# A change to a kernel

A Trainium2 kernel in Tile for eight cores. Each change is traced through the code before it is run; then its result is given, and at the end why.

## The inputs

From the reference program:

~~~python
kernel_name = 'mk_decoder_postln_d1_seqx_r8_4dee4f'
_drawn_inputs = setup_float32
~~~

## The kernel

This version passes the check below.

~~~python
import math
import concourse.bass as bass
import concourse.tile as tile
from concourse import mybir
ACT = mybir.ActivationFunctionType
OP = mybir.AluOpType
AX = mybir.AxisListType
F32 = mybir.dt.float32
F16 = mybir.dt.float16
BF = mybir.dt.bfloat16
E = mybir.EngineType
U32 = mybir.dt.uint32
I32 = mybir.dt.int32
SHARD = ("core_a", "core_b", "hbm")
MAGIC = 12582912.0
TWO_PI = 6.283185
T = 128
def input_shard_spec():
    return {
        "x": (SHARD, None, None),
        "ctx_768": (SHARD, None, None),
        "L0_ffn_W1": (SHARD, None, None),
        "L0_ffn_b1": (SHARD, None),
        "L0_ffn_W2": (SHARD, None, None),
    }
def bcast(ap, parts):
    return ap.unsqueeze(0).broadcast_to([parts] + list(ap.shape))
def kernel(tc: tile.TileContext, ins: dict, outs: list) -> None:
    nc = tc.nc
    V, S, G, PE, SY = nc.vector, nc.scalar, nc.gpsimd, nc.tensor, nc.sync
    ins = {k: v[tuple(slice(None) for _ in v.shape)] for k, v in ins.items()}
    A = {k[8:]: v for k, v in ins.items() if k.startswith("L0_attn_")}
    X = {k[9:]: v for k, v in ins.items() if k.startswith("L0_xattn_")}
    Fn = {k[7:]: v for k, v in ins.items() if k.startswith("L0_ffn_")}
    x_in, ctx_in, out = ins["x"], ins["ctx_768"], outs[0][:, :, :]
    groups = [list(range(8))]
    with (
        tc.tile_pool(name="sb", bufs=1) as sb,
        tc.tile_pool(name="ps", bufs=5, space=bass.MemoryType.PSUM) as psf,
        tc.tile_pool(name="psb", bufs=3, space=bass.MemoryType.PSUM) as psb,
        tc.manual_schedule(engines={E.PE, E.Activation, E.DVE, E.SP}),
    ):
        def st(shape, dt, name):
            return sb.tile(shape, dt, name=name)
        def pt(shape, dt, name):
            return psf.tile(shape, dt, name=name, tag="f")
        def pb(shape, dt, name):
            return psb.tile(shape, dt, name=name, tag="b")
        cw = st([128, 4, 288], BF, "cw")
        SY.dma_start(out=cw[:], in_=bcast(A["conv_w"].rearrange("j o c -> j (o c)"), 128))
        w_in = st([128, 288], BF, "w_in")
        S.dma_start(out=w_in[:], in_=A["in_proj_w"])
        S.preload_act_table_set("natural_log_exp_and_others")
        x_bf = st([56, 2, 128], BF, "x_bf")
        SY.dma_start(out=x_bf[:], in_=x_in.rearrange("b l d -> l b d"))
        ssc = st([T, 32], BF, "ssc")
        SY.dma_start(out=ssc[:], in_=bcast(A["score_scale"], T))
        cb = st([1, 288], BF, "cb")
        SY.dma_start(out=cb[:], in_=A["conv_b"].unsqueeze(0))
        th = st([T, 512], BF, "th")
        SY.dma_start(out=th[:], in_=bcast(A["theta"].flatten(), T))
        dl = st([T, 3], BF, "dl")
        SY.dma_start(out=dl[:], in_=bcast(A["deriv_logits"], T))
        w1 = st([128, 4, 128], BF, "w1")
        ctr = st([125, 2, 12, 96], BF, "ctr")
        SY.dma_start(out=ctr[:].rearrange("p b c d -> p b (c d)"), in_=ctx_in.rearrange("b (p c) d -> p b (c d)", c=12))
        SY.dma_start(out=w1[:], in_=Fn["W1"].rearrange("e (p c) d -> p (e c) d", c=4))
        b1 = st([128, 4], BF, "b1")
        SY.dma_start(out=b1[:], in_=Fn["b1"].rearrange("e (p c) -> p (e c)", c=4))
        wq = st([128, 128], BF, "wq")
        SY.dma_start(out=wq[:], in_=X["Wq"])
        wk = st([96, 128], BF, "wk")
        SY.dma_start(out=wk[:], in_=X["Wk"])
        wo = st([128, 128], BF, "wo")
        SY.dma_start(out=wo[:], in_=A["out_proj_w"])
        w2 = st([128, 512], BF, "w2")
        SY.dma_start(out=w2[:], in_=Fn["W2"].rearrange("e d f -> d (e f)"))
        bq = st([128, 1], BF, "bq")
        SY.dma_start(out=bq[:], in_=X["bq"].unsqueeze(1))
        wv = st([96, 128], BF, "wv")
        SY.dma_start(out=wv[:], in_=X["Wv"])
        bvb = st([T, 128], BF, "bvb")
        SY.dma_start(out=bvb[:], in_=bcast(X["bv"], T))
        wr = st([8, 128], BF, "wr")
        SY.dma_start(out=wr[:], in_=Fn["Wr"])
        br = st([T, 8], BF, "br")
        SY.dma_start(out=br[:], in_=bcast(Fn["br"], T))
        b2 = st([8, 128], BF, "b2")
        SY.dma_start(out=b2[:], in_=Fn["b2"])
        gam = st([T, 128], BF, "gam")
        SY.dma_start(out=gam[:], in_=bcast(Fn["gamma"], T))
        bet = st([T, 128], BF, "bet")
        SY.dma_start(out=bet[:], in_=bcast(Fn["beta"], T))
        idb = st([128, 128], BF, "idb")
        V.memset(idb[:], 1.0)
        G.affine_select(out=idb[:], in_=idb[:], pattern=[[1, 128]], compare_op=OP.is_equal,
                        fill=0.0, base=0, channel_multiplier=-1)
        par = st([T, 1], I32, "par")
        G.iota(par[:], pattern=[[0, 1]], base=0, channel_multiplier=1)
        sl = st([T, 32], BF, "sl")
        G.dma_start(out=sl[:, 0:28], in_=bcast(A["decay_slopes"], T))
        G.dma_start(out=sl[:, 28:32], in_=bcast(A["anchor_slopes"], T))
        wri = st([4, 2, 16], BF, "wri")
        nsb = st([4, 2, 4], BF, "nsb")
        x2b = st([T, 128], BF, "x2b")
        V.memset(x2b[:, 127:128], 1.0)
        xT = st([128, 131], BF, "xT")
        V.memset(xT[:], 0.0)
        ones = st([1, 128], BF, "ones")
        V.memset(ones[:], 1.0)
        epst = st([128, 1], F32, "epst")
        V.memset(epst[:], 1e-5)
        hpi = st([T, 1], F32, "hpi")
        V.memset(hpi[:], math.pi / 2)
        lnb = st([128, 1], F32, "lnb")
        V.memset(lnb[:], -10.0 * math.log(2.0))
        tri = st([T, T], BF, "tri")
        V.memset(tri[:], 1.0)
        blk = st([128, 32, 4], BF, "blk")
        V.memset(blk[:], 1.0)
        pos0 = st([T, 1], I32, "pos0")
        V.tensor_scalar(pos0[:], par[:], 63, None, OP.bitwise_and)
        npos = st([T, 32], F32, "npos")
        V.tensor_scalar(npos[:, 0:28], pos0[:].broadcast_to([T, 28]), 55.0, -55.0, OP.min, OP.add)
        V.tensor_scalar(npos[:, 28:32], pos0[:].broadcast_to([T, 4]), 55.0, -1.0, OP.min, OP.mult)
        G.affine_select(out=tri[:], in_=tri[:], pattern=[[1, T]], compare_op=OP.is_ge,
                        fill=0.0, base=0, channel_multiplier=-1)
        G.memset(tri[0:64, 64:128], 0.0)
        wjg = st([128, 4, 128], BF, "wjg")
        G.tensor_tensor(wjg[:], w_in[:, 128:256].unsqueeze(1).broadcast_to([128, 4, 128]), cw[:, :, 128:256], OP.mult)
        for r, k in enumerate(("W_re", "W_im")):
            G.dma_start(out=wri[:, r], in_=A[k].rearrange("(h m) o -> h (m o)", h=4))
        G.dma_start(out=nsb[:], in_=A["norm_scale"].rearrange("(r h m) -> h r m", r=2, h=4))
        pwx = st([T, 32, 4], BF, "pwx")
        pw = st([T, 32], F32, "pw")
        w1m = st([128, 4, 128], BF, "w1m")
        p_xT = pt([128, 2, 64], BF, "p_xT")
        for b in range(2):
            PE.transpose(p_xT[:, b, 0:56], x_bf[:, b], idb[0:56, 0:56])
        wjx = st([128, 4, 128], BF, "wjx")
        wjs = st([128, 4, 32], BF, "wjs")
        V.tensor_tensor(wjs[:], w_in[:, 256:288].unsqueeze(1).broadcast_to([128, 4, 32]), cw[:, :, 256:288], OP.mult)
        V.tensor_tensor(wjx[:], w_in[:, 0:128].unsqueeze(1).broadcast_to([128, 4, 128]), cw[:, :, 0:128], OP.mult)
        V.tensor_copy(xT[:, 3:131].rearrange("d (b l) -> d b l", b=2)[:, :, 0:56], p_xT[:, :, 0:56])
        p_sr = pb([T, 32], F32, "p_sr")
        p_x = pt([T, 128], F32, "p_x")
        p_g = pt([128, T], F32, "p_g")
        for j in range(4):
            PE.matmul(p_sr[:], xT[:, j:j + T], wjs[:, j], start=j == 0, stop=False)
        PE.matmul(p_sr[:], ones[:], cb[:, 256:288], start=False, stop=True)
        for j in range(4):
            PE.matmul(p_x[:], xT[:, j:j + T], wjx[:, j], start=j == 0, stop=False)
        PE.matmul(p_x[:], ones[:], cb[:, 0:128], start=False, stop=True)
        xv = p_x[:]
        na = st([T, 32], F32, "na")
        V.scalar_tensor_tensor(na[:], sl[:], -1.0, sl[:], OP.mult, OP.min)
        spe = st([T, 32], F32, "spe")
        S.activation(spe[:], na[:], ACT.Exp)
        spl = st([T, 32], F32, "spl")
        S.activation(spl[:], spe[:], ACT.Ln, bias=1.0)
        dmx = st([T, 1], F32, "dmx")
        V.tensor_reduce(dmx[:], dl[:], AX.X, OP.max, negate=True)
        s1 = st([T, 32], F32, "s1")
        V.tensor_tensor(s1[:], p_sr[:], ssc[:], OP.mult)
        sp = st([T, 32], F32, "sp")
        V.scalar_tensor_tensor(sp[:], sl[:], 0.0, spl[:], OP.max, OP.add)
        s2 = st([T, 32], F32, "s2")
        V.tensor_scalar(s2[:], s1[:], 20.0, -20.0, OP.min, OP.max)
        dec = st([T, 32], F32, "dec")
        V.tensor_tensor(dec[:], sp[:], npos[:], OP.mult)
        arg = st([T, 32], F32, "arg")
        V.tensor_tensor(arg[:], dec[:], s2[:], OP.add)
        de = st([T, 3], F32, "de")
        dsum = st([T, 1], F32, "dsum")
        S.activation(de[:], dl[:], ACT.Exp, bias=dmx[:], accum_out=dsum[:])
        S.activation(pw[:], arg[:], ACT.Exp)
        S.preload_act_table_set("silu_and_others")
        G.tensor_copy(pwx[:], pw[:].unsqueeze(2).broadcast_to([T, 32, 4]))
        ph = st([T, 4, 128], F32, "ph")
        rr = st([T, 4, 128], F32, "rr")
        uu = st([T, 4, 128], F16, "uu")
        ua = st([T, 4, 128], F16, "ua")
        sc = st([T, 2, 2, 2, 128], BF, "sc")
        rem = st([T, 2, 4, 128], BF, "rem")
        thv = th[:].rearrange("t (k m) -> t m k", m=4)
        for h in range(2):
            hs = slice(2 * h, 2 * h + 2)
            V.scalar_tensor_tensor(ph[:, hs], xv.unsqueeze(1).broadcast_to([T, 2, 128]), 1.0 / (2 * math.pi), thv[:, hs], OP.mult, OP.mult)
        for h in range(2):
            hs = slice(2 * h, 2 * h + 2)
            V.tensor_scalar(rr[:, hs], ph[:, hs], MAGIC, MAGIC, OP.add, OP.subtract)
        V.tensor_tensor(uu[:, 0:2], ph[:, 0:2], rr[:, 0:2], OP.subtract)
        V.tensor_scalar(ua[:, 0:2].bitcast(mybir.dt.int16), uu[:, 0:2].bitcast(mybir.dt.int16), 0x7FFF, None, OP.bitwise_and)
        V.tensor_tensor(uu[:, 2:4], ph[:, 2:4], rr[:, 2:4], OP.subtract)
        V.tensor_scalar(ua[:, 2:4].bitcast(mybir.dt.int16), uu[:, 2:4].bitcast(mybir.dt.int16), 0x7FFF, None, OP.bitwise_and)
        for h in range(2):
            hs = slice(2 * h, 2 * h + 2)
            S.activation(sc[:, h, 1], uu[:, hs], ACT.Sin, scale=TWO_PI)
            S.activation(sc[:, h, 0], ua[:, hs], ACT.Sin, scale=-TWO_PI, bias=hpi[:])
        pl = st([T, 128], F32, "pl")
        V.tensor_scalar(pl[:], xv, de[:, 2:3], de[:, 1:2], OP.mult, OP.subtract)
        pl2 = st([T, 128], F32, "pl2")
        V.tensor_tensor(pl2[:], pl[:], xv, OP.mult)
        pp = st([T, 128], BF, "pp")
        V.scalar_tensor_tensor(pp[:].rearrange("t (k h) -> t k h", h=4), pl2[:].rearrange("t (k h) -> t k h", h=4),
                               de[:, 0:1], pw[:].unsqueeze(2).broadcast_to([T, 32, 4]), OP.subtract, OP.mult)
        p_den = pt([128, T], F32, "p_den")
        PE.matmul(p_den[:], pwx[:].rearrange("t k h -> t (k h)"), tri[:], start=True, stop=True)
        dn = st([128, T], F32, "dn")
        V.tensor_scalar(dn[:], p_den[:], 1e-4, dsum[:], OP.max, OP.mult)
        dn3 = st([128, T], F32, "dn3")
        V.scalar_tensor_tensor(dn3[:], dn[:], 32e-5, dn[:], OP.mult, OP.mult)
        for j in range(4):
            PE.matmul(p_g[:], wjg[:, j], xT[:, j:j + T], start=j == 0, stop=False)
        PE.matmul(p_g[:], cb[:, 128:256], ones[:], start=False, stop=True)
        gt = st([128, T], F32, "gt")
        S.activation(gt[:], p_g[:], ACT.Silu)
        S.preload_act_table_set("natural_log_exp_and_others")
        wns4 = st([4, 8, 4], BF, "wns4")
        G.tensor_tensor(wns4[:], wri[:].rearrange("p r (m o) -> p (r m) o", o=4),
                        nsb[:].rearrange("p r m -> p (r m)").unsqueeze(2).broadcast_to([4, 8, 4]), OP.mult)
        sel = st([4, 32, 4], BF, "sel")
        G.tensor_scalar(sel[:], idb[0:4, 0:4].unsqueeze(1).broadcast_to([4, 32, 4]), -1.0, None, OP.mult)
        G.affine_select(out=blk[:], in_=blk[:], pattern=[[-4, 32], [0, 4]], compare_op=OP.is_ge,
                        fill=0.0, base=0, channel_multiplier=1)
        G.affine_select(out=blk[:], in_=blk[:], pattern=[[4, 32], [0, 4]], compare_op=OP.is_ge,
                        fill=0.0, base=3, channel_multiplier=-1)
        idf = st([128, 128], F32, "idf")
        G.tensor_copy(idf[:], idb[:])
        G.tensor_tensor(w1m[:], w1[:], w1[:, :, 127:128].broadcast_to([128, 4, 128]), OP.subtract)
        G.tensor_copy(w1m[:, :, 127], b1[:])
        cen = st([128, 128], BF, "cen")
        G.tensor_scalar(cen[:], idb[:], -1.0 / 128, None, OP.add)
        bqx = st([128, 128], BF, "bqx")
        G.tensor_copy(bqx[:], bq[:].broadcast_to([128, 128]))
        iot = st([T, 8], F32, "iot")
        G.iota(iot[:], pattern=[[1, 8]], base=0, channel_multiplier=0, allow_small_or_imprecise_dtypes=True)
        p_wn = pb([128, 32], F32, "p_wn")
        PE.matmul(p_wn[:], sel[:].rearrange("p k h -> p (k h)"), wns4[:].rearrange("p r o -> p (r o)"), start=True, stop=True)
        wns = st([128, 8, 4], BF, "wns")
        V.tensor_copy(wns[:].rearrange("p r o -> p (r o)"), p_wn[:])
        bd = st([128, 8, 32, 4], BF, "bd")
        for r in range(2):
            G.tensor_tensor(bd[:, 4 * r:4 * r + 4], blk[:].unsqueeze(1).broadcast_to([128, 4, 32, 4]),
                            wns[:, 4 * r:4 * r + 4].unsqueeze(2).broadcast_to([128, 4, 32, 4]), OP.mult)
        ctxT = st([96, 3, 2, 4, 125], BF, "ctxT")
        def ctx_tr(i):
            p = pb([96, 2, 4, 128], BF, f"p_t{i}")
            for b in range(2):
                for c in range(4):
                    PE.transpose(p[:, b, c, 0:125], ctr[:, b, 4 * i + c], idb[0:125, 0:125])
            return p
        p_t0 = ctx_tr(0)
        for h in range(2):
            V.tensor_tensor(rem[:, h], sc[:, h].rearrange("t r m k -> t (r m) k"), pp[:].unsqueeze(1).broadcast_to([T, 4, 128]), OP.mult)
        num = st([128, 2, 4, T], BF, "num")
        sq = st([128, 2, 4, T], BF, "sq")
        p_n = []
        for h in range(2):
            p = pt([128, 4, T], F32, f"p_n{h}")
            for m in range(4):
                PE.matmul(p[:, m], rem[:, h, m], tri[:], start=True, stop=True)
            p_n.append(p)
        scl = 1.0 / math.sqrt(128.0)
        p_w3 = pb([128, 3, 128], F32, "p_w3")
        PE.matmul(p_w3[:, 0], wq[:], cen[:], start=True, stop=True)
        PE.matmul(p_w3[:, 1], wo[:], idb[:], start=True, stop=True)
        PE.matmul(p_w3[:, 2, 0:96], wk[:], idb[0:96, 0:96], start=True, stop=True)
        w3 = st([128, 3, 128], BF, "w3")
        wqT, woT, wkT = w3[:, 0], w3[:, 1], w3[:, 2, 0:96]
        V.tensor_copy(num[:, 0], p_n[0][:])
        S.copy(w3[:].rearrange("p a b -> p (a b)")[:, 0:352], p_w3[:].rearrange("p a b -> p (a b)")[:, 0:352])
        V.tensor_copy(num[:, 1], p_n[1][:])
        p_a = pb([128, 96], F32, "p_a")
        PE.matmul(p_a[:], wqT, wkT, start=True, stop=True)
        S.activation(sq[:, 0], p_n[0][:], ACT.Square)
        V.tensor_tensor(sq[:, 1], num[:, 1], num[:, 1], OP.mult)
        wa = st([128, 96], BF, "wa")
        S.copy(wa[:], p_a[:])
        cwo = st([128, 2, 96], BF, "cwo")
        p_b = pb([128, 2, 96], F32, "p_b")
        p_y = pt([128, T], F32, "p_y")
        p_ms = pt([128, T], F32, "p_ms")
        blkf = blk[:].rearrange("p k o -> p (k o)")
        order = [(h, r, m) for h in range(2) for r in range(2) for m in range(2)]
        PE.matmul(p_ms[:], idf[:], dn3[:], start=True, stop=False)
        for n, (h, r, m) in enumerate(order[:4]):
            PE.matmul(p_ms[:], blkf, sq[:, h, 2 * r + m], start=False, stop=False)
        PE.matmul(p_b[:, 0], woT, wa[:], start=True, stop=True)
        PE.matmul(p_b[:, 1], bqx[:], wkT, start=True, stop=True)
        for n, (h, r, m) in enumerate(order[4:]):
            PE.matmul(p_ms[:], blkf, sq[:, h, 2 * r + m], start=False, stop=n == 3)
        for n, (h, r, m) in enumerate(order):
            PE.matmul(p_y[:], bd[:, 4 * r + 2 * h + m].rearrange("p k o -> p (k o)"), num[:, h, 2 * r + m], start=n == 0, stop=n == 7)
        V.tensor_copy(cwo[:], p_b[:])
        lv = st([128, T], F32, "lv")
        S.activation(lv[:], p_ms[:], ACT.Ln, scale=2.0 ** -25)
        gr = st([128, T], F32, "gr")
        S.activation(gr[:], lv[:], ACT.Exp, scale=-0.5, bias=lnb[:])
        yg0 = st([128, T], F32, "yg0")
        V.tensor_tensor(yg0[:], p_y[:], gt[:], OP.mult)
        yg = st([128, T], BF, "yg")
        V.tensor_tensor(yg[:], yg0[:], gr[:], OP.mult)
        wrT = st([128, 8], F32, "wrT")
        xTv = xT[:, 3:131]
        p_o = pt([T, 128], F32, "p_o")
        PE.matmul(p_o[:], xTv, idb[:], start=True, stop=False)
        p_q = pt([96, T], F32, "p_q")
        PE.matmul(p_q[:], wa[:], xTv, start=True, stop=False)
        V.tensor_copy(ctxT[:, 0], p_t0[:, :, :, 0:125])
        p_wr = pb([128, 8], BF, "p_wr")
        PE.transpose(p_wr[:], wr[:], idb[0:8, 0:8])
        V.tensor_copy(wrT[:], p_wr[:])
        p_w = pb([128, 8, 128], BF, "p_w")
        for c in range(4):
            PE.transpose(p_w[:, c], w1m[:, c], idb[:])
            PE.transpose(p_w[:, 4 + c], w2[:, c::4], idb[:])
        PE.matmul(p_o[:], yg[:], wo[:], start=False, stop=True)
        PE.matmul(p_q[:], cwo[:, 0], yg[:], start=False, stop=False)
        cnt = [0]
        def stats(src, mid=None):
            i = cnt[0] = cnt[0] + 1
            bs = st([T, 6], F32, f"bs{i}")
            V.bn_stats(bs[:], src)
            mv = st([T, 2], F32, f"mv{i}")
            V.bn_aggr(mv[:], bs[:])
            l = st([T, 1], F32, f"ll{i}")
            S.activation(l[:], mv[:, 1:2], ACT.Ln, bias=epst[:])
            return mv, l
        def rstd(l):
            rs = st([T, 1], F32, f"rs{cnt[0]}")
            S.activation(rs[:], l[:], ACT.Exp, scale=-0.5)
            return rs
        mv1, l1 = stats(p_o[:])
        wsh = st([128, 8, 128], BF, "wsh")
        sd1 = st([T, 1], F32, "sd1")
        S.activation(sd1[:], l1[:], ACT.Exp, scale=0.5)
        rs1 = rstd(l1)
        zc = st([T, 96], BF, "zc")
        V.tensor_scalar(zc[:], cwo[:, 1], sd1[:], None, OP.mult)
        p_t1 = ctx_tr(1)
        PE.matmul(p_q[:], zc[:], idb[:], start=False, stop=True)
        S.copy(wsh[:], p_w[:])
        qk = st([96, T], BF, "qk")
        V.tensor_scalar(qk[:], p_q[:], scl, None, OP.mult)
        wall = st([128, 8, 8, 128], BF, "wall")
        with tc.collective(replica_groups=groups, shared_outs=[wall[:]], sems=1) as cc:
            (recv,) = cc.sems
            inc = cc.remote_dma_broadcast_einops(wall[:].rearrange("p e c f -> p e (c f)"), wsh[:].rearrange("p c f -> p (c f)"),
                                                 remote_sem=recv, repeat="R p f -> S p R f")
            cc.wait_inc(recv, inc, acquire=[wall[:]])
        nm = st([T, 3], F32, "nm")
        nb = st([T, 3], F32, "nb")
        ssum = st([T, 3], F32, "ssum")
        ex = st([T, 12, 125], BF, "ex")
        exT = st([125, 12, T], BF, "exT")
        octT = st([96, 3, T], BF, "octT")
        x1 = st([T, 128], F32, "x1")
        x1v = st([T, 128], F32, "x1v")
        p_O = []
        p_s = []
        def scores(i):
            p = pt([T, 500], F32, f"p_s{i}")
            for b in range(2):
                PE.matmul(p[64 * b:64 * b + 64], qk[:, 64 * b:64 * b + 64], ctxT[:, i, b].rearrange("d c p -> d (c p)"), start=True, stop=True)
            p_s.append(p)
        def smax(i):
            V.tensor_reduce(nm[:, i:i + 1], p_s[i][:], AX.X, OP.max, negate=True)
            if i == 0:
                V.tensor_tensor(nb[:, 0:1], nm[:, 0:1], rs1[:], OP.mult)
            else:
                V.scalar_tensor_tensor(nb[:, i:i + 1], nm[:, i:i + 1], rs1[:], nb[:, i - 1:i], OP.mult, OP.min)
        def sexp(i):
            S.activation(ex[:, 4 * i:4 * i + 4].rearrange("q c p -> q (c p)"), p_s[i][:], ACT.Exp, bias=nb[:, i:i + 1],
                         scale=rs1[:], accum_out=ssum[:, i:i + 1])
        p_e = []
        def extr(i):
            p = pb([125, 4, T], BF, f"p_e{i}")
            for c in range(4):
                PE.transpose(p[:, c], ex[:, 4 * i + c], idb[:])
            p_e.append(p)
        p_oc = []
        def pctx(i):
            p = pt([96, T], F32, f"p_oc{i}")
            for b in range(2):
                for c in range(4):
                    PE.matmul(p[:, 64 * b:64 * b + 64], ctr[:, b, 4 * i + c], exT[:, 4 * i + c, 64 * b:64 * b + 64], start=c == 0, stop=c == 3)
            p_oc.append(p)
        def pv(i):
            p = pt([T, 128], F32, f"p_O{i}")
            PE.matmul(p[:], octT[:, i], wv[:], start=True, stop=True)
            p_O.append(p)
        V.tensor_copy(ctxT[:, 1], p_t1[:, :, :, 0:125])
        scores(0)
        p_t2 = ctx_tr(2)
        scores(1)
        smax(0)
        V.tensor_copy(ctxT[:, 2], p_t2[:, :, :, 0:125])
        sexp(0)
        scores(2)
        smax(1)
        sexp(1)
        smax(2)
        sexp(2)
        V.tensor_scalar(x1[:], p_o[:], mv1[:, 0:1], rs1[:], OP.subtract, OP.mult)
        extr(0)
        V.tensor_copy(exT[:, 0:4], p_e[0][:])
        extr(1)
        V.tensor_tensor(x1v[:], x1[:], bvb[:], OP.add)
        pctx(0)
        V.tensor_copy(exT[:, 4:8], p_e[1][:])
        V.tensor_copy(octT[:, 0], p_oc[0][:])
        extr(2)
        pctx(1)
        V.tensor_copy(exT[:, 8:12], p_e[2][:])
        pv(0)
        ff = st([T, 2], F32, "ff")
        S.activation(ff[:], nb[:, 0:2], ACT.Exp, scale=-1.0, bias=nb[:, 2:3])
        S.copy(octT[:, 1], p_oc[1][:])
        pctx(2)
        pv(1)
        sa = st([T, 3], F32, "sa")
        V.scalar_tensor_tensor(sa[:, 0:1], ssum[:, 0:1], ff[:, 0:1], ssum[:, 2:3], OP.mult, OP.add)
        V.scalar_tensor_tensor(sa[:, 1:2], ssum[:, 1:2], ff[:, 1:2], sa[:, 0:1], OP.mult, OP.add)
        V.reciprocal(sa[:, 2:3], sa[:, 1:2])
        fr = st([T, 2], F32, "fr")
        V.tensor_scalar(fr[:], ff[:], sa[:, 2:3], None, OP.mult)
        S.copy(octT[:, 2], p_oc[2][:])
        a0 = st([T, 128], F32, "a0")
        V.scalar_tensor_tensor(a0[:], p_O[0][:], fr[:, 0:1], x1v[:], OP.mult, OP.add)
        a1 = st([T, 128], F32, "a1")
        V.scalar_tensor_tensor(a1[:], p_O[1][:], fr[:, 1:2], a0[:], OP.mult, OP.add)
        pv(2)
        r2 = st([T, 128], F32, "r2")
        V.scalar_tensor_tensor(r2[:], p_O[2][:], sa[:, 2:3], a1[:], OP.mult, OP.add)
        mv2, l2 = stats(r2[:])
        rs2 = rstd(l2)
        V.tensor_scalar(x2b[:, 0:127], r2[:, 0:127], mv2[:, 0:1], rs2[:], OP.subtract, OP.mult)
        x2 = st([T, 128], F32, "x2")
        V.tensor_scalar(x2[:], r2[:], mv2[:, 0:1], rs2[:], OP.subtract, OP.mult)
        xbt = st([T, 128], F32, "xbt")
        G.tensor_tensor(xbt[:], x2[:], bet[:], OP.add)
        p_x2b = pt([128, T], BF, "p_x2b")
        PE.transpose(p_x2b[:], x2b[:], idb[:])
        x2T = st([128, T], BF, "x2T")
        S.copy(x2T[:], p_x2b[:])
        p_x2 = pt([128, T], F32, "p_x2")
        PE.transpose(p_x2[:], x2[:], idf[:])
        x2Tf = st([128, T], F32, "x2Tf")
        V.tensor_copy(x2Tf[:], p_x2[:])
        hT = st([128, 8, 4, T], BF, "hT")
        p_h = [None] * 8
        def first(e):
            p_h[e] = pt([128, 4, T], F32, f"p_h{e}")
            for c in range(4):
                PE.matmul(p_h[e][:, c], wall[:, e, c], x2T[:], start=True, stop=True)
        def relu(e, eng):
            if eng is S:
                S.activation(hT[:, e], p_h[e][:], ACT.Relu)
            else:
                V.tensor_scalar(hT[:, e], p_h[e][:], 0.0, None, OP.max)
        p_oe = [None] * 8
        def second(e):
            p_oe[e] = pb([T, 128], F32, f"p_oe{e}")
            for c in range(4):
                PE.matmul(p_oe[e][:], hT[:, e, c], wall[:, e, 4 + c], start=c == 0, stop=c == 3)
        first(0)
        p_lg = pt([T, 8], F32, "p_lg")
        PE.matmul(p_lg[:], x2Tf[:], wrT[:], start=True, stop=True)
        first(1)
        first(2)
        lg = st([T, 8], F32, "lg")
        V.tensor_tensor(lg[:], p_lg[:], br[:], OP.add)
        mx = st([T, 8], F32, "mx")
        V.max(mx[:], lg[:])
        nm1 = st([T, 1], F32, "nm1")
        V.tensor_scalar(nm1[:], mx[:, 0:1], -1.0, None, OP.mult)
        ix = st([T, 8], U32, "ix")
        V.max_index(ix[:], mx[:], lg[:])
        relu(0, S)
        ew = st([T, 1], F32, "ew")
        S.activation(ew[:], mx[:, 1:2], ACT.Exp, bias=nm1[:])
        relu(1, V)
        ixf = st([T, 2], F32, "ixf")
        V.tensor_copy(ixf[:], ix[:, 0:2])
        ew1 = st([T, 1], F32, "ew1")
        V.tensor_scalar(ew1[:], ew[:], 1.0, None, OP.add)
        tw1 = st([T, 2], F32, "tw1")
        V.reciprocal(tw1[:, 0:1], ew1[:])
        relu(2, S)
        V.tensor_tensor(tw1[:, 1:2], tw1[:, 0:1], ew[:], OP.mult)
        ra = st([T, 8], F32, "ra")
        rb = st([T, 8], F32, "rb")
        rw = st([T, 8], F32, "rw")
        rwb = st([T, 8], BF, "rwb")
        V.tensor_scalar(ra[:], iot[:], ixf[:, 0:1], tw1[:, 0:1], OP.is_equal, OP.mult)
        V.tensor_scalar(rb[:], iot[:], ixf[:, 1:2], tw1[:, 1:2], OP.is_equal, OP.mult)
        V.tensor_tensor(rw[:], ra[:], rb[:], OP.add)
        V.tensor_tensor(rwb[:], ra[:], rb[:], OP.add)
        second(0)
        first(3)
        second(1)
        first(4)
        p_rT = pt([8, T], BF, "p_rT")
        PE.transpose(p_rT[:], rwb[:], idb[:])
        rT = st([8, T], BF, "rT")
        relu(3, S)
        S.copy(rT[:], p_rT[:])
        acc = x2
        def combine(e, acc):
            nacc = st([T, 128], F32, f"acc{e}")
            V.scalar_tensor_tensor(nacc[:], p_oe[e][:], rw[:, e:e + 1], acc[:], OP.mult, OP.add)
            return nacc
        relu(4, V)
        acc = combine(0, acc)
        second(2)
        first(5)
        acc = combine(1, acc)
        relu(5, S)
        acc = combine(2, acc)
        second(3)
        first(6)
        p_b2 = pt([T, 128], F32, "p_b2")
        PE.matmul(p_b2[:], rT[:], b2[:], start=True, stop=True)
        relu(6, S)
        acc = combine(3, acc)
        second(4)
        first(7)
        acc2 = st([T, 128], F32, "accb")
        V.tensor_tensor(acc2[:], p_b2[:], acc[:], OP.add)
        acc = acc2
        relu(7, S)
        second(5)
        acc = combine(4, acc)
        second(6)
        acc = combine(5, acc)
        second(7)
        acc = combine(6, acc)
        acc = combine(7, acc)
        mv3, l3 = stats(acc[:])
        rs3 = rstd(l3)
        y4 = st([T, 128], F32, "y4")
        V.scalar_tensor_tensor(y4[:], acc[:], mv3[:, 0:1], gam[:], OP.subtract, OP.mult)
        y5 = st([T, 128], F32, "y5")
        V.scalar_tensor_tensor(y5[:], y4[:], rs3[:], xbt[:], OP.mult, OP.add)
        mv4, l4 = stats(y5[:])
        rs4 = rstd(l4)
        mine = st([T, 128], BF, "mine")
        V.tensor_scalar(mine[:], y5[:], mv4[:, 0:1], rs4[:], OP.subtract, OP.mult)
        every = st([T, 8, 128], BF, "every")
        with tc.collective(replica_groups=groups, shared_outs=[every[:]], sems=1) as cc:
            (recv,) = cc.sems
            inc = cc.remote_dma_broadcast_einops(every[:], mine[:], remote_sem=recv, repeat="R p f -> S p R f")
            cc.wait_inc(recv, inc, acquire=[every[:]])
        for b in range(2):
            (SY, S)[b].dma_start(out=out.rearrange("(r b) l d -> b l r d", b=2)[b], in_=every[64 * b:64 * b + 56])
~~~

## The check

Each version is built for the chip and then run in the instruction-level simulator with its race detector on. The run must end, and the outputs must be finite and agree with the reference within bounds. A version can fail by a data race, a semaphore race, a deadlock, NaN or inf, wrong values, a read of memory that it has not written, or a refusal by the build. The simulator fills memory that was never written with NaN and refuses most reads of bytes that still belong to an earlier tile. Tile gives a tile its slot at its first write; tiles of one tag take their slots in the order in which the code first writes them, while other ready work may be reordered; a deadlock over slots is found when the kernel is built. The race detector takes semaphore waits and drains, with what follows from them, as order. Queue order serves between TensorE's matmuls and transposes, except in the row-tile case below; on another engine it does not order a compute instruction's write after an earlier compute instruction's read, whatever the distance. It also counts as data races, when nothing orders them, two engines on one PSUM bank and 32-partition quadrant, reads included; two matmuls from different row tiles of one tiling mode into one bank and quadrant; and two Pool instructions in which different Q7 cores both read or both write the same 16 partitions, the cores being counted from each operand's start partition. A wait on an engine's compute instruction covers its earlier compute instructions. Most reads of SBUF or PSUM bytes last written under another tensor's name are refused, padding included.

## Change 1, to the kernel above

~~~diff
--- before.py
+++ after.py
@@ -53,14 +53,13 @@
         S.preload_act_table_set("natural_log_exp_and_others")
         x_bf = st([56, 2, 128], BF, "x_bf")
         SY.dma_start(out=x_bf[:], in_=x_in.rearrange("b l d -> l b d"))
+        sl = st([T, 32], BF, "sl")
+        SY.dma_start(out=sl[:, 0:28], in_=bcast(A["decay_slopes"], T))
+        SY.dma_start(out=sl[:, 28:32], in_=bcast(A["anchor_slopes"], T))
         ssc = st([T, 32], BF, "ssc")
         SY.dma_start(out=ssc[:], in_=bcast(A["score_scale"], T))
-        cb = st([1, 288], BF, "cb")
-        SY.dma_start(out=cb[:], in_=A["conv_b"].unsqueeze(0))
         th = st([T, 512], BF, "th")
         SY.dma_start(out=th[:], in_=bcast(A["theta"].flatten(), T))
-        dl = st([T, 3], BF, "dl")
-        SY.dma_start(out=dl[:], in_=bcast(A["deriv_logits"], T))
         w1 = st([128, 4, 128], BF, "w1")
         ctr = st([125, 2, 12, 96], BF, "ctr")
         SY.dma_start(out=ctr[:].rearrange("p b c d -> p b (c d)"), in_=ctx_in.rearrange("b (p c) d -> p b (c d)", c=12))
@@ -91,15 +90,18 @@
         SY.dma_start(out=gam[:], in_=bcast(Fn["gamma"], T))
         bet = st([T, 128], BF, "bet")
         SY.dma_start(out=bet[:], in_=bcast(Fn["beta"], T))
+        pool_order = tc.manual_schedule(engines={E.Pool})
+        pool_order.__enter__()
         idb = st([128, 128], BF, "idb")
         V.memset(idb[:], 1.0)
         G.affine_select(out=idb[:], in_=idb[:], pattern=[[1, 128]], compare_op=OP.is_equal,
                         fill=0.0, base=0, channel_multiplier=-1)
         par = st([T, 1], I32, "par")
         G.iota(par[:], pattern=[[0, 1]], base=0, channel_multiplier=1)
-        sl = st([T, 32], BF, "sl")
-        G.dma_start(out=sl[:, 0:28], in_=bcast(A["decay_slopes"], T))
-        G.dma_start(out=sl[:, 28:32], in_=bcast(A["anchor_slopes"], T))
+        cb = st([1, 288], BF, "cb")
+        G.dma_start(out=cb[:], in_=A["conv_b"].unsqueeze(0))
+        dl = st([T, 3], BF, "dl")
+        G.dma_start(out=dl[:], in_=bcast(A["deriv_logits"], T))
         wri = st([4, 2, 16], BF, "wri")
         nsb = st([4, 2, 4], BF, "nsb")
         x2b = st([T, 128], BF, "x2b")
@@ -123,16 +125,20 @@
         npos = st([T, 32], F32, "npos")
         V.tensor_scalar(npos[:, 0:28], pos0[:].broadcast_to([T, 28]), 55.0, -55.0, OP.min, OP.add)
         V.tensor_scalar(npos[:, 28:32], pos0[:].broadcast_to([T, 4]), 55.0, -1.0, OP.min, OP.mult)
+        wz = st([128, 128], BF, "wz")
+        V.memset(wz[:], 0.0)
         G.affine_select(out=tri[:], in_=tri[:], pattern=[[1, T]], compare_op=OP.is_ge,
                         fill=0.0, base=0, channel_multiplier=-1)
         G.memset(tri[0:64, 64:128], 0.0)
         wjg = st([128, 4, 128], BF, "wjg")
         G.tensor_tensor(wjg[:], w_in[:, 128:256].unsqueeze(1).broadcast_to([128, 4, 128]), cw[:, :, 128:256], OP.mult)
+        idf = st([128, 128], F32, "idf")
+        cen = st([128, 128], BF, "cen")
+        G.tensor_scalar(cen[:], idb[:], -1.0 / 128, None, OP.add)
         for r, k in enumerate(("W_re", "W_im")):
             G.dma_start(out=wri[:, r], in_=A[k].rearrange("(h m) o -> h (m o)", h=4))
         G.dma_start(out=nsb[:], in_=A["norm_scale"].rearrange("(r h m) -> h r m", r=2, h=4))
         pwx = st([T, 32, 4], BF, "pwx")
-        pw = st([T, 32], F32, "pw")
         w1m = st([128, 4, 128], BF, "w1m")
         p_xT = pt([128, 2, 64], BF, "p_xT")
         for b in range(2):
@@ -142,40 +148,39 @@
         V.tensor_tensor(wjs[:], w_in[:, 256:288].unsqueeze(1).broadcast_to([128, 4, 32]), cw[:, :, 256:288], OP.mult)
         V.tensor_tensor(wjx[:], w_in[:, 0:128].unsqueeze(1).broadcast_to([128, 4, 128]), cw[:, :, 0:128], OP.mult)
         V.tensor_copy(xT[:, 3:131].rearrange("d (b l) -> d b l", b=2)[:, :, 0:56], p_xT[:, :, 0:56])
+        na = st([T, 32], F32, "na")
+        V.scalar_tensor_tensor(na[:], sl[:], -1.0, sl[:], OP.mult, OP.min)
         p_sr = pb([T, 32], F32, "p_sr")
         p_x = pt([T, 128], F32, "p_x")
         p_g = pt([128, T], F32, "p_g")
         for j in range(4):
             PE.matmul(p_sr[:], xT[:, j:j + T], wjs[:, j], start=j == 0, stop=False)
         PE.matmul(p_sr[:], ones[:], cb[:, 256:288], start=False, stop=True)
+        PE.matmul(p_x[:], ones[:], cb[:, 0:128], start=True, stop=False)
         for j in range(4):
-            PE.matmul(p_x[:], xT[:, j:j + T], wjx[:, j], start=j == 0, stop=False)
-        PE.matmul(p_x[:], ones[:], cb[:, 0:128], start=False, stop=True)
+            PE.matmul(p_x[:], xT[:, j:j + T], wjx[:, j], start=False, stop=j == 3)
         xv = p_x[:]
-        na = st([T, 32], F32, "na")
-        V.scalar_tensor_tensor(na[:], sl[:], -1.0, sl[:], OP.mult, OP.min)
         spe = st([T, 32], F32, "spe")
         S.activation(spe[:], na[:], ACT.Exp)
         spl = st([T, 32], F32, "spl")
         S.activation(spl[:], spe[:], ACT.Ln, bias=1.0)
+        sp = st([T, 32], F32, "sp")
+        V.scalar_tensor_tensor(sp[:], sl[:], 0.0, spl[:], OP.max, OP.add)
+        s1 = st([T, 32], F32, "s1")
+        V.tensor_tensor(s1[:], p_sr[:], ssc[:], OP.mult)
+        dec = st([T, 32], F32, "dec")
+        V.tensor_tensor(dec[:], sp[:], npos[:], OP.mult)
+        s2 = st([T, 32], F32, "s2")
+        V.tensor_scalar(s2[:], s1[:], 20.0, -20.0, OP.min, OP.max)
         dmx = st([T, 1], F32, "dmx")
         V.tensor_reduce(dmx[:], dl[:], AX.X, OP.max, negate=True)
-        s1 = st([T, 32], F32, "s1")
-        V.tensor_tensor(s1[:], p_sr[:], ssc[:], OP.mult)
-        sp = st([T, 32], F32, "sp")
-        V.scalar_tensor_tensor(sp[:], sl[:], 0.0, spl[:], OP.max, OP.add)
-        s2 = st([T, 32], F32, "s2")
-        V.tensor_scalar(s2[:], s1[:], 20.0, -20.0, OP.min, OP.max)
-        dec = st([T, 32], F32, "dec")
-        V.tensor_tensor(dec[:], sp[:], npos[:], OP.mult)
         arg = st([T, 32], F32, "arg")
         V.tensor_tensor(arg[:], dec[:], s2[:], OP.add)
         de = st([T, 3], F32, "de")
         dsum = st([T, 1], F32, "dsum")
         S.activation(de[:], dl[:], ACT.Exp, bias=dmx[:], accum_out=dsum[:])
-        S.activation(pw[:], arg[:], ACT.Exp)
+        S.activation(pwx[:], arg[:].unsqueeze(2).broadcast_to([T, 32, 4]), ACT.Exp)
         S.preload_act_table_set("silu_and_others")
-        G.tensor_copy(pwx[:], pw[:].unsqueeze(2).broadcast_to([T, 32, 4]))
         ph = st([T, 4, 128], F32, "ph")
         rr = st([T, 4, 128], F32, "rr")
         uu = st([T, 4, 128], F16, "uu")
@@ -189,33 +194,27 @@
         for h in range(2):
             hs = slice(2 * h, 2 * h + 2)
             V.tensor_scalar(rr[:, hs], ph[:, hs], MAGIC, MAGIC, OP.add, OP.subtract)
+        pl = st([T, 128], F32, "pl")
+        pl2 = st([T, 128], F32, "pl2")
+        pp = st([T, 128], BF, "pp")
         V.tensor_tensor(uu[:, 0:2], ph[:, 0:2], rr[:, 0:2], OP.subtract)
+        V.tensor_scalar(pl[:], xv, de[:, 2:3], de[:, 1:2], OP.mult, OP.subtract)
         V.tensor_scalar(ua[:, 0:2].bitcast(mybir.dt.int16), uu[:, 0:2].bitcast(mybir.dt.int16), 0x7FFF, None, OP.bitwise_and)
         V.tensor_tensor(uu[:, 2:4], ph[:, 2:4], rr[:, 2:4], OP.subtract)
+        V.tensor_tensor(pl2[:], pl[:], xv, OP.mult)
         V.tensor_scalar(ua[:, 2:4].bitcast(mybir.dt.int16), uu[:, 2:4].bitcast(mybir.dt.int16), 0x7FFF, None, OP.bitwise_and)
         for h in range(2):
             hs = slice(2 * h, 2 * h + 2)
             S.activation(sc[:, h, 1], uu[:, hs], ACT.Sin, scale=TWO_PI)
             S.activation(sc[:, h, 0], ua[:, hs], ACT.Sin, scale=-TWO_PI, bias=hpi[:])
-        pl = st([T, 128], F32, "pl")
-        V.tensor_scalar(pl[:], xv, de[:, 2:3], de[:, 1:2], OP.mult, OP.subtract)
-        pl2 = st([T, 128], F32, "pl2")
-        V.tensor_tensor(pl2[:], pl[:], xv, OP.mult)
-        pp = st([T, 128], BF, "pp")
-        V.scalar_tensor_tensor(pp[:].rearrange("t (k h) -> t k h", h=4), pl2[:].rearrange("t (k h) -> t k h", h=4),
-                               de[:, 0:1], pw[:].unsqueeze(2).broadcast_to([T, 32, 4]), OP.subtract, OP.mult)
+        V.scalar_tensor_tensor(pp[:], pl2[:], de[:, 0:1], pwx[:].rearrange("t k h -> t (k h)"), OP.subtract, OP.mult)
         p_den = pt([128, T], F32, "p_den")
         PE.matmul(p_den[:], pwx[:].rearrange("t k h -> t (k h)"), tri[:], start=True, stop=True)
-        dn = st([128, T], F32, "dn")
-        V.tensor_scalar(dn[:], p_den[:], 1e-4, dsum[:], OP.max, OP.mult)
-        dn3 = st([128, T], F32, "dn3")
-        V.scalar_tensor_tensor(dn3[:], dn[:], 32e-5, dn[:], OP.mult, OP.mult)
         for j in range(4):
             PE.matmul(p_g[:], wjg[:, j], xT[:, j:j + T], start=j == 0, stop=False)
         PE.matmul(p_g[:], cb[:, 128:256], ones[:], start=False, stop=True)
         gt = st([128, T], F32, "gt")
         S.activation(gt[:], p_g[:], ACT.Silu)
-        S.preload_act_table_set("natural_log_exp_and_others")
         wns4 = st([4, 8, 4], BF, "wns4")
         G.tensor_tensor(wns4[:], wri[:].rearrange("p r (m o) -> p (r m) o", o=4),
                         nsb[:].rearrange("p r m -> p (r m)").unsqueeze(2).broadcast_to([4, 8, 4]), OP.mult)
@@ -225,16 +224,8 @@
                         fill=0.0, base=0, channel_multiplier=1)
         G.affine_select(out=blk[:], in_=blk[:], pattern=[[4, 32], [0, 4]], compare_op=OP.is_ge,
                         fill=0.0, base=3, channel_multiplier=-1)
-        idf = st([128, 128], F32, "idf")
-        G.tensor_copy(idf[:], idb[:])
-        G.tensor_tensor(w1m[:], w1[:], w1[:, :, 127:128].broadcast_to([128, 4, 128]), OP.subtract)
-        G.tensor_copy(w1m[:, :, 127], b1[:])
-        cen = st([128, 128], BF, "cen")
-        G.tensor_scalar(cen[:], idb[:], -1.0 / 128, None, OP.add)
         bqx = st([128, 128], BF, "bqx")
         G.tensor_copy(bqx[:], bq[:].broadcast_to([128, 128]))
-        iot = st([T, 8], F32, "iot")
-        G.iota(iot[:], pattern=[[1, 8]], base=0, channel_multiplier=0, allow_small_or_imprecise_dtypes=True)
         p_wn = pb([128, 32], F32, "p_wn")
         PE.matmul(p_wn[:], sel[:].rearrange("p k h -> p (k h)"), wns4[:].rearrange("p r o -> p (r o)"), start=True, stop=True)
         wns = st([128, 8, 4], BF, "wns")
@@ -243,6 +234,12 @@
         for r in range(2):
             G.tensor_tensor(bd[:, 4 * r:4 * r + 4], blk[:].unsqueeze(1).broadcast_to([128, 4, 32, 4]),
                             wns[:, 4 * r:4 * r + 4].unsqueeze(2).broadcast_to([128, 4, 32, 4]), OP.mult)
+        G.tensor_copy(idf[:], idb[:])
+        G.tensor_tensor(w1m[:], w1[:], w1[:, :, 127:128].broadcast_to([128, 4, 128]), OP.subtract)
+        G.tensor_copy(w1m[:, :, 127], b1[:])
+        iot = st([T, 8], F32, "iot")
+        G.iota(iot[:], pattern=[[1, 8]], base=0, channel_multiplier=0, allow_small_or_imprecise_dtypes=True)
+        pool_order.__exit__(None, None, None)
         ctxT = st([96, 3, 2, 4, 125], BF, "ctxT")
         def ctx_tr(i):
             p = pb([96, 2, 4, 128], BF, f"p_t{i}")
@@ -250,9 +247,22 @@
                 for c in range(4):
                     PE.transpose(p[:, b, c, 0:125], ctr[:, b, 4 * i + c], idb[0:125, 0:125])
             return p
+        scl = 1.0 / math.sqrt(128.0)
+        p_w3 = pb([128, 3, 128], F32, "p_w3")
+        PE.matmul(p_w3[:, 0], wq[:], cen[:], start=True, stop=True)
+        PE.matmul(p_w3[:, 1], wo[:], idb[:], start=True, stop=True)
+        PE.matmul(p_w3[:, 2, 0:96], wk[:], idb[0:96, 0:96], start=True, stop=True)
+        w3 = st([128, 3, 128], BF, "w3")
+        wqT, woT, wkT = w3[:, 0], w3[:, 1], w3[:, 2, 0:96]
+        S.copy(w3[:].rearrange("p a b -> p (a b)")[:, 0:352], p_w3[:].rearrange("p a b -> p (a b)")[:, 0:352])
+        S.preload_act_table_set("natural_log_exp_and_others")
         p_t0 = ctx_tr(0)
         for h in range(2):
             V.tensor_tensor(rem[:, h], sc[:, h].rearrange("t r m k -> t (r m) k"), pp[:].unsqueeze(1).broadcast_to([T, 4, 128]), OP.mult)
+        dn = st([128, T], F32, "dn")
+        V.tensor_scalar(dn[:], p_den[:], 1e-4, dsum[:], OP.max, OP.mult)
+        dn3 = st([128, T], F32, "dn3")
+        V.scalar_tensor_tensor(dn3[:], dn[:], 32e-5, dn[:], OP.mult, OP.mult)
         num = st([128, 2, 4, T], BF, "num")
         sq = st([128, 2, 4, T], BF, "sq")
         p_n = []
@@ -261,15 +271,7 @@
             for m in range(4):
                 PE.matmul(p[:, m], rem[:, h, m], tri[:], start=True, stop=True)
             p_n.append(p)
-        scl = 1.0 / math.sqrt(128.0)
-        p_w3 = pb([128, 3, 128], F32, "p_w3")
-        PE.matmul(p_w3[:, 0], wq[:], cen[:], start=True, stop=True)
-        PE.matmul(p_w3[:, 1], wo[:], idb[:], start=True, stop=True)
-        PE.matmul(p_w3[:, 2, 0:96], wk[:], idb[0:96, 0:96], start=True, stop=True)
-        w3 = st([128, 3, 128], BF, "w3")
-        wqT, woT, wkT = w3[:, 0], w3[:, 1], w3[:, 2, 0:96]
         V.tensor_copy(num[:, 0], p_n[0][:])
-        S.copy(w3[:].rearrange("p a b -> p (a b)")[:, 0:352], p_w3[:].rearrange("p a b -> p (a b)")[:, 0:352])
         V.tensor_copy(num[:, 1], p_n[1][:])
         p_a = pb([128, 96], F32, "p_a")
         PE.matmul(p_a[:], wqT, wkT, start=True, stop=True)
@@ -293,6 +295,7 @@
         for n, (h, r, m) in enumerate(order):
             PE.matmul(p_y[:], bd[:, 4 * r + 2 * h + m].rearrange("p k o -> p (k o)"), num[:, h, 2 * r + m], start=n == 0, stop=n == 7)
         V.tensor_copy(cwo[:], p_b[:])
+        V.tensor_copy(ctxT[:, 0], p_t0[:, :, :, 0:125])
         lv = st([128, T], F32, "lv")
         S.activation(lv[:], p_ms[:], ACT.Ln, scale=2.0 ** -25)
         gr = st([128, T], F32, "gr")
@@ -307,14 +310,10 @@
         PE.matmul(p_o[:], xTv, idb[:], start=True, stop=False)
         p_q = pt([96, T], F32, "p_q")
         PE.matmul(p_q[:], wa[:], xTv, start=True, stop=False)
-        V.tensor_copy(ctxT[:, 0], p_t0[:, :, :, 0:125])
         p_wr = pb([128, 8], BF, "p_wr")
         PE.transpose(p_wr[:], wr[:], idb[0:8, 0:8])
         V.tensor_copy(wrT[:], p_wr[:])
-        p_w = pb([128, 8, 128], BF, "p_w")
-        for c in range(4):
-            PE.transpose(p_w[:, c], w1m[:, c], idb[:])
-            PE.transpose(p_w[:, 4 + c], w2[:, c::4], idb[:])
+        p_t1 = ctx_tr(1)
         PE.matmul(p_o[:], yg[:], wo[:], start=False, stop=True)
         PE.matmul(p_q[:], cwo[:, 0], yg[:], start=False, stop=False)
         cnt = [0]
@@ -333,22 +332,19 @@
             return rs
         mv1, l1 = stats(p_o[:])
         wsh = st([128, 8, 128], BF, "wsh")
+        V.tensor_copy(ctxT[:, 1], p_t1[:, :, :, 0:125])
         sd1 = st([T, 1], F32, "sd1")
         S.activation(sd1[:], l1[:], ACT.Exp, scale=0.5)
         rs1 = rstd(l1)
         zc = st([T, 96], BF, "zc")
         V.tensor_scalar(zc[:], cwo[:, 1], sd1[:], None, OP.mult)
-        p_t1 = ctx_tr(1)
+        p_t2 = ctx_tr(2)
         PE.matmul(p_q[:], zc[:], idb[:], start=False, stop=True)
-        S.copy(wsh[:], p_w[:])
+        S.copy(ctxT[:, 2], p_t2[:, :, :, 0:125])
         qk = st([96, T], BF, "qk")
         V.tensor_scalar(qk[:], p_q[:], scl, None, OP.mult)
+        p_w = pb([128, 8, 128], BF, "p_w")
         wall = st([128, 8, 8, 128], BF, "wall")
-        with tc.collective(replica_groups=groups, shared_outs=[wall[:]], sems=1) as cc:
-            (recv,) = cc.sems
-            inc = cc.remote_dma_broadcast_einops(wall[:].rearrange("p e c f -> p e (c f)"), wsh[:].rearrange("p c f -> p (c f)"),
-                                                 remote_sem=recv, repeat="R p f -> S p R f")
-            cc.wait_inc(recv, inc, acquire=[wall[:]])
         nm = st([T, 3], F32, "nm")
         nb = st([T, 3], F32, "nb")
         ssum = st([T, 3], F32, "ssum")
@@ -390,14 +386,20 @@
             p = pt([T, 128], F32, f"p_O{i}")
             PE.matmul(p[:], octT[:, i], wv[:], start=True, stop=True)
             p_O.append(p)
-        V.tensor_copy(ctxT[:, 1], p_t1[:, :, :, 0:125])
         scores(0)
-        p_t2 = ctx_tr(2)
         scores(1)
+        scores(2)
         smax(0)
-        V.tensor_copy(ctxT[:, 2], p_t2[:, :, :, 0:125])
+        for c in range(4):
+            PE.transpose(p_w[:, c], w1m[:, c], idb[:])
+            PE.transpose(p_w[:, 4 + c], w2[:, c::4], idb[:])
+        S.copy(wsh[:], p_w[:])
+        with tc.collective(replica_groups=groups, shared_outs=[wall[:]], sems=1) as cc:
+            (recv,) = cc.sems
+            inc = cc.remote_dma_broadcast_einops(wall[:].rearrange("p e c f -> p e (c f)"), wsh[:].rearrange("p c f -> p (c f)"),
+                                                 remote_sem=recv, repeat="R p f -> S p R f")
+            cc.wait_inc(recv, inc, acquire=[wall[:]])
         sexp(0)
-        scores(2)
         smax(1)
         sexp(1)
         smax(2)
@@ -412,7 +414,6 @@
         V.tensor_copy(octT[:, 0], p_oc[0][:])
         extr(2)
         pctx(1)
-        V.tensor_copy(exT[:, 8:12], p_e[2][:])
         pv(0)
         ff = st([T, 2], F32, "ff")
         S.activation(ff[:], nb[:, 0:2], ACT.Exp, scale=-1.0, bias=nb[:, 2:3])
@@ -422,6 +423,7 @@
         sa = st([T, 3], F32, "sa")
         V.scalar_tensor_tensor(sa[:, 0:1], ssum[:, 0:1], ff[:, 0:1], ssum[:, 2:3], OP.mult, OP.add)
         V.scalar_tensor_tensor(sa[:, 1:2], ssum[:, 1:2], ff[:, 1:2], sa[:, 0:1], OP.mult, OP.add)
+        V.tensor_copy(exT[:, 8:12], p_e[2][:])
         V.reciprocal(sa[:, 2:3], sa[:, 1:2])
         fr = st([T, 2], F32, "fr")
         V.tensor_scalar(fr[:], ff[:], sa[:, 2:3], None, OP.mult)
~~~

### Trace

1. The hunks, in order.
 - (a) `sl` loads move from `G` to `SY`; `cb` and `dl` loads move from `SY` to `G`.
 - (b) `pool_order = tc.manual_schedule(engines={E.Pool})` is entered by hand before `idb` and exited after `iot`.
 - (c) New `wz` [128,128] BF with a memset; `cen` moves early; `idf` is named early and written late.
 - (d) `na` moves up; the `p_x` bias matmul now comes first; `sp`, `s1`, `dec`, `s2`, `dmx` are permuted.
 - (e) `pw` is gone; ACT writes `pwx` from a broadcast `arg`; `pp` reads `pwx`.
 - (f) `pl`, `pl2` are interleaved with `uu`, `ua`; `dn`, `dn3` go after `rem`.
 - (g) `p_w3` and its copy move ahead of `p_t0`; the log/exp table preload follows that copy (tag b).
 - (h) The `ctxT` copies move; `p_t1`, `p_t2` come earlier; `ctxT[:, 2]` is copied by ACT.
 - (i) `p_w`, `wsh` and the first collective go after `scores(2)` and `smax(0)`.
 - (j) The `exT[:, 8:12]` copy goes after the second `sa` line.

2. Hunk (a). The Trainium skill's DMA page says a cast needs the GpSimd queue, so the question is whether `sl` on `SY` casts. `sl` is BF. The passing code loads BF tiles on `SY` from `score_scale`, `theta`, `deriv_logits` and others, and `_drawn_inputs = setup_float32` draws all inputs together. Nothing printed gives `decay_slopes` or `anchor_slopes` a dtype of its own. The dtype declaration itself is not printed, so a small risk stays. The two `sl` pieces cover columns 0:28 and 28:32, so all 32 columns are written before `na` reads them. `cb` and `dl` on `G` are plain copies, which SWDGE permits.

3. Hunk (b). Pool's order becomes: `idb`, `par`, DMA `cb`, DMA `dl`, `tri` twice, `wjg`, `cen`, three small DMAs, `wns4`, `sel`, `blk` twice, `bqx`, two `bd`, `idf`, `w1m` twice, `iot`. Can it close a cycle with the other fixed orders?
 - `bd` needs `wns` (DVE), which needs `p_wn` (PE), which needs `sel` and `wns4`, both earlier on Pool.
 - PE reaches `p_wn` after `p_den` (`pwx`, `tri`) and `p_g` (`wjg`, `cb`), all earlier on Pool or from ACT.
 - DVE reaches `wns` after `pp`, which needs ACT's `pwx`. ACT's `pwx` needs `arg` and its earlier `de` needs `dmx`, from `dl`. None waits on Pool work after `bd`.
 - `p_ms` on PE needs `idf`, which follows `bd` on Pool. `bd` needs nothing later than `wns`. No cycle.
 How an inner `manual_schedule` combines with the outer one is not printed. In the region, every Pool operand starts at partition 0, so core k handles the same partitions in each pair; the different-core rule is not met.

4. Hunk (c). `wz` is written by DVE and read by nothing; 256 bytes per partition are added and 128 for `pw` removed, so space is no concern. `cen` reads `idb` after the select that finishes it. `idf` is first read by the `p_ms` matmul, in code after `G.tensor_copy(idf[:], idb[:])`. `w1m` columns are overwritten at 127 by `b1` after the subtraction, as needed. `iot` is written before `ra` reads it.

5. Hunk (d), `p_x`. The bias matmul has `start=True` with `ones` [1,128] and `cb[:, 0:128]`, giving a [128,128] output. It writes all four quadrants and all 128 columns, so its bits cover everything. The four others have `start=False`, and `stop=j == 3` ends the group. The PSUM page says the first matmul clears and the rest add, so the sum is that of before. Does the bias matmul's small K put it against another row tile in a bank? Its operands start at partition 0, so it sits at row position 0, and the K=128 matmuls also start there. Just before it, `p_sr`'s bias writes a b-tag bank, not `p_x`'s. Closed.

6. Hunk (d), vector order. `sp` needs ACT's `spl`, from `spe`, from `na`; `na` is now earlier. `dec` follows `sp` and `npos`; `arg` follows `dec` and `s2`; `s2` follows `s1`. `dmx` precedes ACT's `de`. Every read has its write earlier.

7. Hunk (e). `arg[:].unsqueeze(2).broadcast_to([T, 32, 4])` is a stepped SBUF read with step 0 inside; the output is [T,32,4] BF in SBUF. ACT takes both. The flat index k*4+h of `pwx` matches the `(k h)` view formerly used for `pp`, so shapes and meaning hold. The numerator weight is now rounded to bf16. `p_den` already used the bf16 `pwx`, so numerator and denominator now share one rounding, and `pp` is bf16 anyway. The difference is about 2^-9 relative; not a visible value fault. No other reader of `pw` remains.

8. Hunk (f). `pl` needs `de` from ACT. ACT's queue up to `de` needs `na` and `dmx`, both before on DVE. `pl2` and `pp` follow. `dn` reads `p_den` after `rem`; `rem` needs `sc` from ACT, whose inputs `uu`, `ua` are earlier. `dn3` precedes the `num` copies, while PE needs it only at `p_ms`.

9. Hunk (g). ACT now stops at the `w3` copy until `p_w3`. PE gets there after `p_wn`, needing Pool's `sel`; nothing on that path needs later ACT work. The table switch follows `Silu` and the copy; the ScalarE page says copy is filler in every set. `Square`, `Ln` and `Exp` come after the preload. Columns 0:352 of `p_w3` are exactly 128+128+96, all written.

10. Tag b, three slots. First writes: `p_sr`, `p_wn`, `p_w3`, `p_t0`, `p_a`, `p_b`, `p_wr`, `p_t1`, `p_t2`, `p_w`, `p_e0`...
 - `p_t0` takes `p_sr`'s slot, freed by `s1`.
 - `p_a` takes `p_wn`'s, freed by `wns`; `p_b` takes `p_w3`'s, freed by ACT's copy.
 - `p_wr` takes `p_a`'s (freed by `wa`) or `p_t0`'s, freed by the `ctxT[:, 0]` copy placed right after `cwo`, before `wrT` on DVE.
 - `p_t1` and `p_t2` need `cwo`, `ctxT[:, 0]` or `wrT`; all earlier on DVE than their dependants.
 - `p_w` needs one of `wrT`, the `ctxT[:, 1]` copy or the ACT copy, all before `scores` finish.
 - `p_e0` to `p_e2` need those and `wsh`. `wsh` comes before `sexp(0)` on ACT, and its PE transposes come before `extr(0)`. No cycle.

11. Tag f, five slots. Order: `p_xT`, `p_x`, `p_den`, `p_g`, `p_n0`, `p_n1`, `p_ms`, `p_y`, `p_o`, `p_q`, `p_s0`, `p_s1`, `p_s2`, `p_oc0`. `p_y` is the eighth: `dn`, which frees `p_den`, stands before. With `scores(2)` earlier, the live tiles are `p_o` and three `p_s`; `p_y` is freed by `yg0`, `p_ms` by `lv`, both earlier. `p_oc0` needs a free slot; `p_o` is read last by `x1`, which DVE runs before `exT[:, 0:4]`. Closed.

12. Hunk (h). `S.copy(ctxT[:, 2], p_t2[:, :, :, 0:125])` reads only written columns. Its slice is disjoint from DVE's slices, and `scores(2)` comes after it. ACT reaches it after `rs1`, which needs `p_o`; PE writes `p_t2` without needing ACT beyond that. `zc` on DVE waits on `sd1`, before it on ACT.

13. Hunk (i). `p_w` receives indices 0..3 and 4..7, so all eight are written before `wsh`. The collective reads `wsh` whole after the ACT write, keeps its own semaphore and its acquire of `wall`, and `wall` is first read in `first(0)`. All cores run the same order, so none holds back a send that a peer needs first. The engine on which it waits is not printed.

14. Hunk (j). DVE before the moved copy needs `ff` and `ssum`. ACT runs `ff` after `sexp(2)` and before `S.copy(octT[:, 1])`. PE's `pctx(2)` waits on the copy; ACT's `octT[:, 2]` copy waits on `pctx(2)`. DVE `a0` needs `pv(0)`, before `pctx(2)` on PE. No loop, and `exT[:, 8:12]` is written before its only read.

15. No fault was met. The riskiest new access is PE's use of late Pool outputs under a fixed Pool order; it closes because `bd` waits only on `wns`, whose Pool inputs stand earlier. What remains is the unprinted nesting of `manual_schedule` and the dtype of the slopes. The forecast is a pass.

Verdict before the run: it passes the check (chance of passing: 83 in 100).

### Result

The version read memory that it had not written, or went out of bounds.

~~~text
concourse.bass_interp.WorkerFailure: Worker process crashed during simulation: 1 (exit code 1), 2 (exit code 1), 3 (exit code 1), 4 (exit code 1), 5 (exit code 1), 6 (exit code 1), 7 (exit code 1), 8 (exit code 1)
Worker 1 raised RuntimeError: Attempt to read data for sbuf tensor exT_423 (id: 104) accessed memory that's uninitialized
(The other workers' errors are in this exception's `raised`, and on stderr.)
~~~

## Trying a fix

Worker 1 reports a read of `exT_423` (id 104) that finds uninitialized memory; the other workers crash too, but their errors are not printed. `pctx(2)` reads `exT[:, 4 * i + c, ...]` for c from 0 to 3, that is chunks 8 to 11. Their only writer is `V.tensor_copy(exT[:, 8:12], p_e[2][:])`. Hunk (j) put that copy after the second `sa` line, and the call `pctx(2)` stands above `sa`. Program order therefore gives PE nothing to wait for. `pctx(0)` and `pctx(1)` still follow their copies. The repair has to place the write before the read in code. Moving `pctx(2)` and `pv(1)` below the copy does so and keeps the new DVE order; putting the copy back would undo hunk (j).

~~~diff
--- before.py
+++ after.py
@@ -419,10 +419,10 @@
         S.activation(ff[:], nb[:, 0:2], ACT.Exp, scale=-1.0, bias=nb[:, 2:3])
         S.copy(octT[:, 1], p_oc[1][:])
-        pctx(2)
-        pv(1)
         sa = st([T, 3], F32, "sa")
         V.scalar_tensor_tensor(sa[:, 0:1], ssum[:, 0:1], ff[:, 0:1], ssum[:, 2:3], OP.mult, OP.add)
         V.scalar_tensor_tensor(sa[:, 1:2], ssum[:, 1:2], ff[:, 1:2], sa[:, 0:1], OP.mult, OP.add)
         V.tensor_copy(exT[:, 8:12], p_e[2][:])
+        pctx(2)
+        pv(1)
         V.reciprocal(sa[:, 2:3], sa[:, 1:2])
         fr = st([T, 2], F32, "fr")
~~~

`pctx(2)` now follows the write of chunks 8 to 11 and waits for it. No PE or ACT line lies between the old and the new place, so both queues and the tag f order stay the same. The new wait runs through the two `sa` lines, which need only `ff` and `ssum`, both ahead on ACT, so no cycle arises. What is left is a second fault that the crash hid, or the bf16 rounding of `pwx` against the bounds. Chance of passing: 88 in 100.

The patched version passed the check.

The pass confirms that the place of `pctx(2)` was the fault. The patch cures it: chunks 8 to 11 are written before they are read. The DVE order of hunk (j) stays, but `pctx(2)` now also waits for `ff` and both `sa` lines. Putting the copy back above `pctx(2)` is the other place. No hunk was tested alone, and the patched version was not run on a chip.

## Why change 1 failed

Tile builds a read-after-write edge only to a write already traced, so a copy traced later becomes a write after that read. The rule is the language's dependency tracking. Before the change, the copy stood ahead of `pv(0)` and so ahead of its reader. A chip would compute wrongly too: the third chunk's matmuls would take whatever bytes lay there, since the copy waits for them.

The trace in hindsight. Step 14 is wrong about the order of the `exT[:, 8:12]` copy and its reader. It closes with "No loop, and `exT[:, 8:12]` is written before its only read." The step tested whether engines could wait on each other in a cycle, and assumed that the copy still preceded its reader. It even says "PE's `pctx(2)` waits on the copy", an edge that does not exist when the copy is traced later; the kernel before the change and the patched version have it, change 1 does not.

The last two hunks of change 1 show the move, and the kernel prints `pctx(2)` directly after `S.copy(octT[:, 1], p_oc[1][:])`. Reading those in order puts the read first. Step 15 then found no fault and ranked PE's use of late Pool outputs as the riskiest access.

To carry over. When a Tile change moves a write down or a read up, find each reader of those bytes and compare their positions in traced code order, helper calls such as `pctx(2)` included. A manual schedule or an absence of deadlock does not supply the missing read-after-write edge.
